# A change to a kernel

A Trainium2 kernel in raw Bass. Each change is traced through the code before it is run; then its result is given, and at the end why.

## The inputs

From the reference program:

~~~python
kernel_name = 'mk_xattn_ffn_d1_seqx_r8_0a059a'
~~~

The reference program's inputs, by name, type and shape:

~~~text
x: float32 [4, 256, 256]
ctx_1024: float32 [4, 256, 128]
L0_xattn_in_proj_w: float32 [256, 128]
L0_xattn_conv_w: float32 [256, 4]
L0_xattn_conv_b: float32 [256]
L0_xattn_x_proj_w: float32 [40, 256]
L0_xattn_dt_proj_w: float32 [256, 8]
L0_xattn_dt_proj_b: float32 [256]
L0_xattn_A_log: float32 [256, 16]
L0_xattn_D: float32 [256]
L0_ffn_Wg: float32 [256, 8]
L0_ffn_w1: float32 [8, 256, 1024]
L0_ffn_w2: float32 [8, 1024, 256]
~~~

## The kernel

This version passes the check below. Parts that the changes do not touch are left out, as marked.

~~~python
from contextlib import ExitStack
import numpy as np
import concourse.bass as bass
from concourse import mybir
F32 = mybir.dt.float32
F32R = mybir.dt.float32r
BF16 = mybir.dt.bfloat16
U32 = mybir.dt.uint32
ALU = mybir.AluOpType
ACT = mybir.ActivationFunctionType
AX = mybir.AxisListType
P = 128
B, L, DM = 4, 256, 256
DC = 128
DI, DS, TAPS, DR = 256, 16, 4, 8
EC = DI // P
T = B * L
TILES = T // P
HALVES = 2
HT = T // HALVES
HTILES = HT // P
HB = B // HALVES
NE, TOPK, DFF = 8, 2, 1024
CAP = (5 * T * TOPK // NE + 3) // 4
SLOTS = NE * CAP
ET = (CAP + P - 1) // P
EROWS = [min(P, CAP - t * P) for t in range(ET)]
FC = DFF // P
KC = DM // P
ROW = DM + 2
NROWS = T * TOPK
DROPPED = 8192.0
EPS = 1e-5
CB, DTB, DSK, ALOG, NCH = 0, 1, 2, 3, 3 + DS
CID, CTRI, CDST = 0, P, 2 * P
CIOTA = CDST + TILES * TOPK
NCONST = CIOTA + NE
BC = 2 * DS
XPC = 3 * BC + DR
WP = 4
FP = FC // WP
RING = 4
SUMS = 2
AHEAD = RING + 1
PROJ, DELTA, ZTURN, TURN, LOGIT, COUNT = 3, 5, 8, 2, 4, 9
SILU = RING + 1
def halves(hb):
    return slice(hb * HT, (hb + 1) * HT)
def build(nc, x, ctx_t, inproj_t, xproj_t, dtproj_t, conv_w, chan, wg, w1, w2, consts, sel, out):
    xe_dram = nc.dram_tensor("expert_rows", [SLOTS, ROW], F32, kind="Internal").ap()
    res_dram = nc.dram_tensor("result_rows", [NROWS, DM], F32, kind="Internal").ap()
    last_dram = nc.dram_tensor("last_rows", [T, DM], F32, kind="Internal").ap()
    with ExitStack() as ctx:
        def alloc(stack, name, shape, dt=F32):
            return stack.enter_context(nc.sbuf_tensor(name, shape, dt))
        def sb(name, shape, dt=F32):
            return alloc(ctx, name, shape, dt)
        cst = sb("cst", [P, NCONST])
# ... lines 59 to 62 left out
        w1raw = sb("w1raw", [P, KC, DFF])
        w2raw = sb("w2raw", [P, FC, DM])
        w1hi = sb("w1hi", [P, KC, DFF], F32R)
        w1lo = sb("w1lo", [P, KC, DFF], F32R)
# ... lines 67 to 92 left out
        multi = sb("multi", [P, TILES, NE], BF16)
        pos = sb("pos", [P, TILES, TOPK])
        slot = sb("slot", [P, TILES, TOPK])
        sloti = sb("sloti", [P, TILES, TOPK], U32)
        gates = sb("gates", [P, NE * ET, 1])
        dst = sb("dst", [P, NE * ET, 1], U32)
        scan_mem = ExitStack()
        def sm(name, shape, dt=F32):
            return alloc(scan_mem, name, shape, dt)
        xnat = sm("xnat", [P, TILES, DM])
        zst = sm("zst", [P, TILES, DM])
        xrow = sm("xrow", [P, TILES, TOPK, ROW])
        inps = sm("inps", [P, DI])
        cwb = sm("cwb", [P, TAPS, DI])
        ctxs = sm("ctxs", [P, T])
        xps = sm("xps", [P, EC, XPC])
        dtps = sm("dtps", [3 * BC + DR, DI])
        dtlo = sm("dtlo", [3 * BC + DR, T])
        u = sm("u", [P, EC, T])
        delta = sm("delta", [P, EC, T])
# ... lines 113 to 116 left out
        spr = [sm(f"spr{i}", [P, EC, HT]) for i in range(HALVES)]
        bsb = [sm(f"bsb{i}", [P, HT]) for i in range(RING)]
        dbu = [sm(f"dbu{i}", [P, EC, HT]) for i in range(RING)]
        da = [sm(f"da{i}", [P, EC, HT]) for i in range(RING)]
        h = [sm(f"h{i}", [P, EC, HT]) for i in range(RING)]
        hc = [sm(f"hc{i}", [P, EC, HT]) for i in range(2)]
        zs = w2raw
        spe, spl = [hc[0], w1raw[:, 0, :]], [dbu[0], w1raw[:, 1, :]]
        spe[1], spl[1] = [a.rearrange("p (c t) -> p c t", c=EC) for a in (spe[1], spl[1])]
        xnt = spr[0]
        scan_mem.close()
        w2hi = sb("w2hi", [P, FC, DM], F32R)
        w2lo = sb("w2lo", [P, FC, DM], F32R)
        xe = sb("xe", [P, ET, ROW])
        xthi = sb("xthi", [P, KC, SLOTS], F32R)
        xtlo = sb("xtlo", [P, KC, SLOTS], F32R)
        hthi = sb("hthi", [P, FC, CAP], F32R)
        htlo = sb("htlo", [P, FC, CAP], F32R)
        eot = sb("eot", [P, KC, CAP])
        eo = sb("eo", [P, ET, DM])
        resl = sb("resl", [P, TOPK, TILES, DM])
        lastl = sb("lastl", [P, TILES, DM])
        over = sb("over", [P, ET, 1])
        lastd = sb("lastd", [P, ET, 1], U32)
        ps = ctx.enter_context(nc.psum_tensor("ps", [P, 8, HT], F32))
        y = ps[:, 0:2, :].rearrange("p b (t e) -> p (b t) e", e=DI)
        WORK, CBANK, BBANK = 2, 4, 6
        PBANK, DBANK = [BBANK, WORK], [WORK, WORK + 1, WORK + 1, WORK]
        s = {n: ctx.enter_context(nc.semaphore(n)) for n in (
            "ctx_in0 ctx_in1 inp_in x_in small_in sel_in w1_in w2_in xe_in fill_made xe_filled res_filled "
            "z_stats z_rstd z_scale zs_done zt_psum zt_done wg_psum wg_done "
            "cw_in ch_in cw_done conv_psum u_done xp_psum dtlo_done hi_done stack_done "
            "dt_psum sp_abs sp_exp sp_relu sp_sum sp_ln delta_done du_done a_exp a_done "
            "b_psum first_dbu b_done c_psum da_done scan_done dbu_done mult_done ysum_done "
            "y_half y_used x1_done ln_var ln_rstd ln_scale xn_done xt_psum xt_done lg_psum lg_done top_sub top_exp "
            "multi_done pos_psum pos_done gates_done slots_done scattered "
            "w1hi_done w1lo_done w2hi_done w2lo_done xet_psum xthi_done xtlo_done meta_done "
            "h_psum hthi_done htlo_done o_psum o_done r_psum r_act r_dve res_out "
            "res_in0 res_in1 last_in0 last_in1 last_in2 last_in3 last_out last_dst part_done sum_done out_done dve_step").split()}
        block = ctx.enter_context(nc.Block())
        @block.sync
        def _(sp):
            sp.dma_start(inps[:], inproj_t).then_inc(s["inp_in"], 16)
            for hb in range(HALVES):
                sp.dma_start(ctxs[:, halves(hb)], ctx_t[:, halves(hb)]).then_inc(s[f"ctx_in{hb}"], 16)
            sp.dma_start(xnat[:], x).then_inc(s["x_in"], 16)
            sp.dma_start(cst[:], consts).then_inc(s["small_in"], 16)
            sp.dma_start(dtps[3 * BC:3 * BC + DR, :], dtproj_t).then_inc(s["small_in"], 16)
            sp.dma_start(wgs[:], wg).then_inc(s["small_in"], 16)
            sp.dma_start(sels[:], sel).then_inc(s["sel_in"], 16)
            sp.wait_ge(s["fill_made"], 1)
            sp.dma_start(xe_dram.rearrange("(t p) r -> p t r", p=P),
                         fill[:, None, :].to_broadcast([P, SLOTS // P, ROW])).then_inc(s["xe_filled"], 16)
            sp.dma_start(res_dram.rearrange("(t p) r -> p t r", p=P),
                         fill[:, None, 0:DM].to_broadcast([P, NROWS // P, DM])).then_inc(s["res_filled"], 16)
            sp.dma_start(last_dram.rearrange("(t p) r -> p t r", p=P),
                         fill[:, None, 0:DM].to_broadcast([P, TILES, DM])).then_inc(s["res_filled"], 16)
            sp.wait_ge(s["zt_psum"], TILES // 2)
            sp.dma_start(w2raw[:], w2[0]).then_inc(s["w2_in"], 16)
            sp.wait_ge(s["delta_done"], EC * HALVES)
            sp.dma_start(w1raw[:], w1[0]).then_inc(s["w1_in"], 16)
            def rows_in(e):
                sp.dma_start(xe[:, 0:2, :], xe_dram[e * CAP:e * CAP + 2 * P].rearrange("(t p) r -> p t r", p=P)).then_inc(s["xe_in"], 16)
                sp.dma_start(xe[0:EROWS[2], 2, :], xe_dram[e * CAP + 2 * P:(e + 1) * CAP]).then_inc(s["xe_in"], 16)
            sp.wait_ge(s["scattered"], 16 * TILES * TOPK)
            rows_in(0)
            for e in range(1, NE):
                sp.wait_ge(s["w1hi_done"], WP * e)
                sp.wait_ge(s["w1lo_done"], WP * e)
                sp.dma_start(w1raw[:], w1[e]).then_inc(s["w1_in"], 16)
                sp.wait_ge(s["xet_psum"], e)
                sp.wait_ge(s["meta_done"], 2 * e)
                rows_in(e)
                sp.wait_ge(s["w2hi_done"], WP * e)
                sp.wait_ge(s["w2lo_done"], WP * e)
                sp.dma_start(w2raw[:], w2[e]).then_inc(s["w2_in"], 16)
            sp.wait_ge(s["res_out"], 16 * (NE - 1) * ET)
            for q in range(2):
                for k in range(TOPK):
                    rows = res_dram[k * T + q * HT:k * T + (q + 1) * HT]
                    sp.dma_start(resl[:, k, 4 * q:4 * q + 4, :], rows.rearrange("(t p) d -> p t d", p=P)
                                 ).then_inc(s[f"res_in{q}"], 16)
            sp.wait_ge(s["last_out"], 16 * ET)
            for q in range(4):
                sp.dma_start(lastl[:, 2 * q:2 * q + 2, :],
                             last_dram[q * 2 * P:(q + 1) * 2 * P].rearrange("(t p) d -> p t d", p=P)
                             ).then_inc(s[f"last_in{q}"], 16)
            for q in range(4):
                sp.wait_ge(s["sum_done"], q + 1)
                sp.dma_start(out[q * 2 * P:(q + 1) * 2 * P].rearrange("(t p) d -> p t d", p=P),
                             x1[:, 2 * q:2 * q + 2, :]).then_inc(s["out_done"], 16)
            sp.wait_ge(s["out_done"], 64)
        @block.gpsimd
        def _(pool):
# ... lines 211 to 219 left out
            def max_plus_exp(hb):
                for c in range(EC):
                    pool.wait_ge(s["sp_relu"], hb * EC + c + 1)
                    pool.wait_ge(s["sp_exp"], hb * EC + c + 1)
                    nc.gpsimd.tensor_tensor(spr[hb][:, c, :], spr[hb][:, c, :], spe[hb][:, c, :], ALU.add
                                            ).then_inc(s["sp_sum"], 1)
            def delta_u(hb, chunks):
                for c in chunks:
                    pool.wait_ge(s["delta_done"], EC * hb + c + 1)
                    nc.gpsimd.tensor_tensor(du[:, c, halves(hb)], delta[:, c, halves(hb)],
                                            u[:, c, halves(hb)], ALU.mult).then_inc(s["du_done"], 1)
            def step(hb, g, r):
                pool.wait_ge(s["b_done"], g + 1)
                pool.wait_ge(s["scan_done"], g + 1)
                nc.gpsimd.tensor_tensor(dbu[r][:], du[:, :, halves(hb)],
                                        bsb[r][:, None, :].to_broadcast([P, EC, HT]), ALU.mult
                                        ).then_inc(s["dbu_done"], 1)
            def steps(hb, lo, hi):
                with pool.Fori(lo, hi) as i:
                    for r in range(RING):
                        step(hb, RING * i + r, r)
            def row_rstd(hb):
                tiles = slice(hb * HTILES, (hb + 1) * HTILES)
                pool.wait_ge(s["ln_var"], hb + 1)
                nc.gpsimd.tensor_tensor(rx[:, tiles], vx[:, tiles], nhalf[:, tiles], ALU.pow
                                        ).then_inc(s["ln_rstd"], 1)
            def send(hb):
                pool.wait_ge(s["gates_done"], hb + 1)
                pool.wait_ge(s["slots_done"], hb + 1)
                for j in range(hb * HTILES, (hb + 1) * HTILES):
                    pool.wait_ge(s["xn_done"], j + 1)
                    for k in range(TOPK):
                        nc.gpsimd.indirect_dma_start(
                            xe_dram, bass.IndirectOffsetOnAxis(ap=sloti[:, j, k:k + 1], axis=0),
                            xrow[:, j, k, :], None, bounds_check=SLOTS - 1, oob_is_err=False
                        ).then_inc(s["scattered"], 16)
            max_plus_exp(0)
            delta_u(0, [0])
            pool.wait_ge(s["du_done"], EC)
            for g in range(1, RING):
                step(0, g, g)
            steps(0, 1, 3)
            max_plus_exp(1)
            steps(0, 3, 4)
            delta_u(1, range(EC))
            pool.wait_ge(s["du_done"], EC * HALVES)
            steps(1, 4, 6)
            row_rstd(0)
            steps(1, 6, 8)
            pool.wait_ge(s["xe_filled"], 16)
            send(0)
            row_rstd(1)
            send(1)
            pool.wait_ge(s["res_filled"], 32)
            def send_results(e):
                last = e == NE - 1
                for t in range(ET):
                    if t < 2:
                        pool.wait_ge(s["r_act"], 2 * e + t + 1)
                    else:
                        pool.wait_ge(s["r_dve"], e + 1)
                    rows = lastd[0:EROWS[t], t, :] if last else dst[0:EROWS[t], e * ET + t, :]
                    if last and t == 0:
                        pool.wait_ge(s["last_dst"], 2)
                    nc.gpsimd.indirect_dma_start(
                        last_dram if last else res_dram, bass.IndirectOffsetOnAxis(ap=rows, axis=0),
                        eo[0:EROWS[t], t, :], None, bounds_check=(T if last else NROWS) - 1, oob_is_err=False
                    ).then_inc(s["last_out" if last else "res_out"], 16)
            for e in range(NE):
                pool.wait_ge(s["w2_in"], 16 * (e + 1))
                for m in range(WP):
                    fs = slice(m * FP, (m + 1) * FP)
                    pool.wait_ge(s["w2hi_done"], WP * e + m + 1)
                    nc.gpsimd.tensor_tensor(w2lo[:, fs, :], w2raw[:, fs, :], w2hi[:, fs, :].bitcast(F32),
                                            ALU.subtract).then_inc(s["w2lo_done"], 1)
                if e >= 1:
                    send_results(e - 1)
            send_results(NE - 1)
        @block.scalar
        def _(act):
            act.dma_start(cwb[:], conv_w[None, :, :].to_broadcast([P, TAPS, DI])).then_inc(s["cw_in"], 16)
            act.dma_start(ch[:], chan).then_inc(s["ch_in"], 16)
            act.dma_start(xps[:], xproj_t).then_inc(s["small_in"], 16)
            def conv_silu(hb):
                for c in range(EC):
                    act.wait_ge(s["conv_psum"], hb * EC + c + 1)
                    nc.scalar.activation(u[:, c, halves(hb)], ps[:, WORK + c, :], ACT.Silu,
                                         bias=ch[:, c, CB:CB + 1]).then_inc(s["u_done"], 1)
# ... lines 308 to 317 left out
            def z_silu(tiles):
                for j in tiles:
                    ins = nc.scalar.activation(zs[:, j, :], xnat[:, j, :], ACT.Silu,
                                               bias=nmz[:, j:j + 1], scale=rz[:, j:j + 1])
                ins.then_inc(s["zs_done"], 1)
# ... lines 323 to 348 left out
            def z_turned(m):
                act.wait_ge(s["zt_psum"], m + 1)
                nc.scalar.activation(zst[:, 2 * m:2 * m + 2, :],
                                     ps[:, WORK + m % 2, :].rearrange("p (j d) -> p j d", j=2), ACT.Copy
                                     ).then_inc(s["zt_done"], 1)
# ... lines 354 to 361 left out
            def b_copies(last):
                while copied[0] <= min(last, HALVES * DS - 1):
                    b_copy(copied[0])
                    copied[0] += 1
# ... lines 366 to 375 left out
            def x1_turned(hb, m):
                act.wait_ge(s["xt_psum"], 2 * hb + m + 1)
                nc.scalar.activation(xnt[:, :, m * 2 * P:(m + 1) * 2 * P],
                                     ps[:, WORK + m, :].rearrange("p (c t) -> p c t", c=KC),
                                     ACT.Copy).then_inc(s["xt_done"], 1)
            def logits_out(hb, m):
                act.wait_ge(s["lg_psum"], 2 * hb + m + 1)
                nc.scalar.activation(lg[:, hb * HTILES + 2 * m:hb * HTILES + 2 * m + 2, :],
                                     ps[:, WORK + m, 0:2 * NE].rearrange("p (t e) -> p t e", e=NE),
                                     ACT.Copy).then_inc(s["lg_done"], 1)
            def counts_out(hb):
                act.wait_ge(s["pos_psum"], hb + 1)
                nc.scalar.activation(cum[:], ps[:, WORK, 0:HTILES * NE].rearrange("p (t e) -> p t e", e=NE),
                                     ACT.Copy).then_inc(s["pos_done"], 1)
            def normalise(j):
                act.wait_ge(s["ln_scale"], j // HTILES + 1)
                nc.scalar.activation(xrow[:, j, :, 0:DM],
                                     x1[:, j:j + 1, :].to_broadcast([P, TOPK, DM]), ACT.Identity,
                                     bias=nmx[:, j:j + 1], scale=rx[:, j:j + 1]).then_inc(s["xn_done"], 1)
            def top_exp(hb):
                act.wait_ge(s["top_sub"], hb + 1)
                tiles = slice(hb * HTILES, (hb + 1) * HTILES)
                nc.scalar.activation(etop[:, tiles, :], etop[:, tiles, :], ACT.Exp).then_inc(s["top_exp"], 1)
            act.wait_ge(s["a_done"], 2)
            for g in range(HALVES * DS):
                if g == 0:
                    b_copies(0)
                decay(g)
                b_copies(g + 2)
                if g == SILU:
# ... lines 406 to 425 left out
                if n == COUNT:
                    counts_out(0)
                if LOGIT + 2 <= n < LOGIT + 2 + HTILES:
                    normalise(n - LOGIT - 2)
                if n == COUNT:
                    top_exp(0)
            z_silu(range(HTILES, TILES))
            nc.scalar.activation(warm[:], nhalf[:], ACT.Exp)
            z_turned(2)
            z_turned(3)
            x1_turned(1, 0)
            x1_turned(1, 1)
            logits_out(1, 0)
            logits_out(1, 1)
            normalise(HTILES)
            normalise(HTILES + 1)
            top_exp(1)
            counts_out(1)
            normalise(HTILES + 2)
            normalise(HTILES + 3)
            def split_w1(e, m):
                cols = slice(m * FP * P, (m + 1) * FP * P)
                act.wait_ge(s["w1_in"], 16 * (e + 1))
                act.wait_ge(s["h_psum"], FC * e)
                nc.scalar.activation(w1hi[:, :, cols], w1raw[:, :, cols], ACT.Copy
                                     ).then_inc(s["w1hi_done"], 1)
            def split_w2(e, m):
                fs = slice(m * FP, (m + 1) * FP)
                act.wait_ge(s["w2_in"], 16 * (e + 1))
                act.wait_ge(s["o_psum"], e)
                nc.scalar.activation(w2hi[:, fs, :], w2raw[:, fs, :], ACT.Copy).then_inc(s["w2hi_done"], 1)
            def rows_hi(e):
                act.wait_ge(s["xet_psum"], e + 1)
                nc.scalar.activation(xthi[:, :, bass.ds(e * CAP, CAP)], ps[:, 6:8, 0:CAP], ACT.Copy
                                     ).then_inc(s["xthi_done"], 1)
            def hidden_hi(e, f):
                act.wait_ge(s["h_psum"], e * FC + f + 1)
                nc.scalar.activation(hthi[:, f, :], ps[:, f % 4, 0:CAP], ACT.Relu).then_inc(s["hthi_done"], 1)
            def gated_rows(e):
                act.wait_ge(s["r_psum"], e + 1)
                act.wait_ge(s["res_out"], 16 * ET * e)
                for t in range(2):
                    nc.scalar.activation(eo[:, t, :], ps[:, 6, t * DM:(t + 1) * DM], ACT.Copy,
                                         scale=gates[:, bass.ds(e * ET + t, 1), 0]).then_inc(s["r_act"], 1)
            def expert(e, first, last):
                for f in range(FC):
                    hidden_hi(e, f)
                    if f < WP:
                        split_w2(e, f)
                    if f == 3 and not first:
                        gated_rows(e - 1)
                if not last:
                    rows_hi(e + 1)
                    for m in range(WP):
                        split_w1(e + 1, m)
                act.wait_ge(s["o_psum"], e + 1)
                nc.scalar.activation(eot[:], ps[:, 4:6, 0:CAP], ACT.Copy).then_inc(s["o_done"], 1)
            for m in range(WP):
                split_w1(0, m)
            rows_hi(0)
            expert(0, True, False)
            with act.Fori(1, NE - 1) as e:
                expert(e, False, False)
            expert(NE - 1, False, True)
            gated_rows(NE - 1)
        @block.tensor
        def _(pe):
# ... lines 493 to 528 left out
            def c_cast(hb, g, n, par):
                pe.wait_ge(s["mult_done"], RING + g - SUMS + 1)
                nc.tensor.matmul(ps[:, CBANK + par, :], sels[:, bass.ds((DS + n) * P, P)],
                                 stack[:, halves(hb)], start=True, stop=True).then_inc(s["c_psum"], 1)
# ... lines 533 to 590 left out
            def step(hb, n, par):
                g = hb * DS + n
                for cast, lead in ((c_cast, 1), (b_cast, AHEAD)):
                    if not isinstance(n, int) or n + lead < DS:
                        cast(hb, g + lead, n + lead, (par + lead) % SUMS)
                    elif hb + 1 < HALVES:
                        cast(hb + 1, g + lead, n + lead - DS, (par + lead) % SUMS)
                if not isinstance(n, int) or n > 0 or hb > 0:
                    if isinstance(n, int) and n == 0:
                        state_sum(g - 1, 1 - par, last=True)
                    else:
                        state_sum(g - 1, 1 - par)
# ... lines 603 to 673 left out
            def split_mm(out_, hi_a, lo_a, hi_b, lo_b, start, stop):
                nc.tensor.matmul(out_, hi_a, hi_b, start=start, stop=False)
                nc.tensor.matmul(out_, hi_a, lo_b, start=False, stop=False)
                return nc.tensor.matmul(out_, lo_a, hi_b, start=False, stop=stop)
            def turn_rows(e):
                pe.wait_ge(s["xe_in"], 32 * (e + 1))
                for c in range(KC):
                    for t in range(ET):
                        ins = nc.tensor.transpose(ps[:, 6 + c, t * P:t * P + EROWS[t]],
                                                  xe[0:EROWS[t], t, c * P:(c + 1) * P],
                                                  cst[0:EROWS[t], CID:CID + EROWS[t]])
                ins.then_inc(s["xet_psum"], 1)
            def turn_results(e):
                pe.wait_ge(s["o_done"], e + 1)
                for t in range(ET):
                    for c in range(KC):
                        ins = nc.tensor.transpose(
                            ps[0:EROWS[t], 6 + t // 2, (t % 2) * DM + c * P:(t % 2) * DM + (c + 1) * P],
                            eot[:, c, t * P:t * P + EROWS[t]], ident)
                ins.then_inc(s["r_psum"], 1)
            def expert(e, first, last):
                pe.wait_ge(s["xthi_done"], e + 1)
                pe.wait_ge(s["xtlo_done"], e + 1)
                slots = bass.ds(e * CAP, CAP)
                for f in range(FC):
                    if f % FP == 0:
                        pe.wait_ge(s["w1hi_done"], WP * e + f // FP + 1)
                        pe.wait_ge(s["w1lo_done"], WP * e + f // FP + 1)
                    if f >= 4:
                        pe.wait_ge(s["htlo_done"], e * FC + f - 3)
                    fs = slice(f * P, (f + 1) * P)
                    for c in range(KC):
                        ins = split_mm(ps[:, f % 4, 0:CAP], w1hi[:, c, fs], w1lo[:, c, fs],
                                       xthi[:, c, slots], xtlo[:, c, slots], c == 0, c == KC - 1)
                    ins.then_inc(s["h_psum"], 1)
                    if f == 1 and not first:
                        turn_results(e - 1)
                if not last:
                    if not first:
                        pe.wait_ge(s["r_act"], 2 * e)
                        pe.wait_ge(s["r_dve"], e)
                    turn_rows(e + 1)
                pe.wait_ge(s["o_done"], e)
                for f in range(FC):
                    if f % FP == 0:
                        pe.wait_ge(s["w2hi_done"], WP * e + f // FP + 1)
                        pe.wait_ge(s["w2lo_done"], WP * e + f // FP + 1)
                    pe.wait_ge(s["htlo_done"], e * FC + f + 1)
                    for c in range(KC):
                        cs = slice(c * P, (c + 1) * P)
                        ins = split_mm(ps[:, 4 + c, 0:CAP], w2hi[:, f, cs], w2lo[:, f, cs],
                                       hthi[:, f, :], htlo[:, f, :], f == 0, f == FC - 1)
                ins.then_inc(s["o_psum"], 1)
            pe.wait_ge(s["scattered"], 16 * TILES * TOPK)
            pe.wait_ge(s["w1hi_done"], WP)
            for _ in range(7):
                nc.tensor.matmul(ps[:, 4, :], w1hi[:, 0, 0:P], w1hi[:, 0, 0:HT], start=True, stop=True)
            turn_rows(0)
            expert(0, True, False)
            with pe.Fori(1, NE - 1) as e:
                expert(e, False, False)
            expert(NE - 1, False, True)
            pe.wait_ge(s["r_act"], 2 * (NE - 1))
            turn_results(NE - 1)
        @block.vector
        def _(dve):
            linked = [0]
            def link(ins):
                linked[0] += 1
                ins.then_inc(s["dve_step"], 1)
                dve.wait_ge(s["dve_step"], linked[0])
            dve.wait_ge(s["inp_in"], 16)
            dve.wait_ge(s["cw_in"], 16)
            nc.vector.tensor_tensor(cwb[:], cwb[:], inps[:, None, :].to_broadcast([P, TAPS, DI]), ALU.mult
                                    ).then_inc(s["cw_done"], 1)
            dve.sem_inc(s["mult_done"], RING)
            for r in range(RING):
                nc.vector.memset(da[r][:].rearrange("p c (b l) -> p (c b) l", l=L)[:, :, 0:1], 0.0
                                 ).then_inc(s["scan_done"], 1)
            dve.wait_ge(s["x_in"], 16)
# ... lines 754 to 758 left out
            link(ins)
            nc.vector.tensor_scalar(vz[:], mvz[:, :, 1], EPS, None, ALU.add).then_inc(s["z_stats"], 1)
            dve.wait_ge(s["z_rstd"], 1)
            nc.vector.scalar_tensor_tensor(out=nmz[:], in0=mvz[:, :, 0], scalar=-1.0, in1=rz[:],
                                           op0=ALU.mult, op1=ALU.mult).then_inc(s["z_scale"], 1)
            dve.wait_ge(s["wg_psum"], 1)
            nc.vector.scalar_tensor_tensor(
                out=wgs[:], in0=ps[:, 0:1, 0:NE].to_broadcast([P, KC, NE]), scalar=-1.0 / DM, in1=wgs[:],
                op0=ALU.mult, op1=ALU.add).then_inc(s["wg_done"], 1)
            def parts(hb):
                cols = halves(hb)
# ... lines 770 to 791 left out
                    nc.vector.tensor_tensor(d, spl[hb][:, c, :], d, ALU.add).then_inc(s["delta_done"], 1)
# ... lines 793 to 816 left out
            def mult(g, r):
                dve.wait_ge(s["scan_done"], g + RING + 1)
                dve.wait_ge(s["c_psum"], g + 1)
                dve.wait_ge(s["ysum_done"], g + 1)
                bank = CBANK + r % SUMS
                nc.vector.tensor_tensor(hc[r % SUMS][:], h[r][:],
                                        ps[:, bank:bank + 1, :].to_broadcast([P, EC, HT]),
                                        ALU.mult).then_inc(s["mult_done"], 1)
            def step(g, r):
                scan(g + 1, (r + 1) % RING)
                mult(g, r)
# ... lines 828 to 831 left out
            def gate_y(hb, m):
                tiles = slice(hb * HTILES + 2 * m, hb * HTILES + 2 * m + 2)
                return nc.vector.tensor_tensor(x1[:, tiles, :], y[:, 2 * m:2 * m + 2, :], zst[:, tiles, :],
                                               ALU.mult)
# ... lines 836 to 839 left out
            def variance(hb):
                tiles = slice(hb * HTILES, (hb + 1) * HTILES)
                dve.wait_ge(s["x1_done"], 2 * hb + 2)
                for j in range(hb * HTILES, (hb + 1) * HTILES):
                    ins = nc.vector.bn_stats(stats[:, j, :], x1[:, j, :])
                link(ins)
                for j in range(hb * HTILES, (hb + 1) * HTILES):
                    ins = nc.vector.bn_aggr(mvx[:, j, :], stats[:, j, :])
                link(ins)
                nc.vector.tensor_scalar(vx[:, tiles], mvx[:, tiles, 1], EPS, None, ALU.add
                                        ).then_inc(s["ln_var"], 1)
# ... lines 851 to 877 left out
            def place(hb):
                tiles = slice(hb * HTILES, (hb + 1) * HTILES)
                dve.wait_ge(s["top_exp"], hb + 1)
                link(nc.vector.tensor_reduce(rsum[:, tiles], etop[:, tiles, :], AX.X, ALU.add))
                link(nc.vector.reciprocal(rsum[:, tiles], rsum[:, tiles]))
                nc.vector.tensor_tensor(xrow[:, tiles, :, DM], etop[:, tiles, 0:TOPK],
                                        rsum[:, tiles, None].to_broadcast([P, HTILES, TOPK]), ALU.mult
                                        ).then_inc(s["gates_done"], 1)
                dve.wait_ge(s["pos_done"], hb + 1)
                link(nc.vector.tensor_tensor(ohc[:, tiles, :, :], oh[:, tiles, :, :],
                                             cum[:, :, None, :].to_broadcast([P, HTILES, TOPK, NE]), ALU.mult))
                link(nc.vector.tensor_reduce(pos[:, tiles, :], ohc[:, tiles, :, :], AX.X, ALU.add))
                link(nc.vector.scalar_tensor_tensor(out=slot[:, tiles, :], in0=topf[:, tiles, :],
                                                    scalar=float(CAP), in1=pos[:, tiles, :],
                                                    op0=ALU.mult, op1=ALU.add))
                link(nc.vector.tensor_scalar(pos[:, tiles, :], pos[:, tiles, :], float(CAP), DROPPED,
                                             ALU.is_ge, ALU.mult))
                nc.vector.tensor_tensor(sloti[:, tiles, :], slot[:, tiles, :], pos[:, tiles, :], ALU.add
                                        ).then_inc(s["slots_done"], 1)
            dve.wait_ge(s["delta_done"], EC)
            nc.vector.tensor_tensor(du[:, 1, halves(0)], delta[:, 1, halves(0)], u[:, 1, halves(0)],
                                    ALU.mult).then_inc(s["du_done"], 1)
            dve.wait_ge(s["du_done"], EC)
            dve.wait_ge(s["b_done"], 1)
            nc.vector.tensor_tensor(dbu[0][:], du[:, :, halves(0)],
                                    bsb[0][:, None, :].to_broadcast([P, EC, HT]), ALU.mult
# ... lines 904 to 924 left out
            choose(0)
            steps(6, 7)
            place(0)
            for r in range(RING - 1):
                step(2 * DS - RING + r, r)
            mult(2 * DS - 1, RING - 1)
            dve.wait_ge(s["zt_done"], 4)
            dve.wait_ge(s["y_half"], HALVES)
            link(gate_y(1, 0))
            add_x(1, 0)
            dve.wait_ge(s["ysum_done"], HALVES * DS + SUMS)
            link(gate_y(1, 1))
            add_x(1, 1)
            variance(1)
            choose(1)
            place(1)
            def low_w1(e, m):
                cols = slice(m * FP * P, (m + 1) * FP * P)
                dve.wait_ge(s["w1hi_done"], WP * e + m + 1)
                nc.vector.tensor_tensor(w1lo[:, :, cols], w1raw[:, :, cols], w1hi[:, :, cols].bitcast(F32),
                                        ALU.subtract).then_inc(s["w1lo_done"], 1)
            def rows_lo(e):
                slots = bass.ds(e * CAP, CAP)
                dve.wait_ge(s["xe_in"], 32 * (e + 1))
                for t0, t1, rows in ((0, 2, P), (2, 3, EROWS[2])):
                    tiles = bass.ds(e * ET + t0, t1 - t0)
                    nc.vector.tensor_copy(gates[0:rows, tiles, :], xe[0:rows, t0:t1, DM:DM + 1])
                    nc.vector.tensor_copy(dst[0:rows, tiles, :], xe[0:rows, t0:t1, DM + 1:ROW]
                                          ).then_inc(s["meta_done"], 1)
                dve.wait_ge(s["xthi_done"], e + 1)
                nc.vector.tensor_tensor(xtlo[:, :, slots], ps[:, 6:8, 0:CAP], xthi[:, :, slots].bitcast(F32),
                                        ALU.subtract).then_inc(s["xtlo_done"], 1)
            def hidden_lo(e, f):
                dve.wait_ge(s["hthi_done"], e * FC + f + 1)
                nc.vector.scalar_tensor_tensor(out=htlo[:, f, :], in0=ps[:, f % 4, 0:CAP], scalar=0.0,
                                               in1=hthi[:, f, :].bitcast(F32), op0=ALU.max,
                                               op1=ALU.subtract).then_inc(s["htlo_done"], 1)
            def gated_rows(e):
                t = ET - 1
                dve.wait_ge(s["r_psum"], e + 1)
                dve.wait_ge(s["res_out"], 16 * ET * e)
                nc.vector.tensor_scalar(eo[0:EROWS[t], t, :], ps[0:EROWS[t], 7, 0:DM],
                                        gates[0:EROWS[t], bass.ds(e * ET + t, 1), 0], None, ALU.mult
                                        ).then_inc(s["r_dve"], 1)
            def expert(e, first, last):
                for f in range(FC):
                    hidden_lo(e, f)
                    if f == 3 and not first:
                        gated_rows(e - 1)
                if not last:
                    rows_lo(e + 1)
                    for m in range(WP):
                        low_w1(e + 1, m)
            for m in range(WP):
                low_w1(0, m)
            rows_lo(0)
            expert(0, True, False)
            with dve.Fori(1, NE - 1) as e:
                expert(e, False, False)
            for t0, t1, rows in ((0, 2, P), (2, 3, EROWS[2])):
                number = xe[0:rows, t0:t1, DM + 1:ROW]
# ... lines 986 to 991 left out
            for q in range(2):
                dve.wait_ge(s[f"res_in{q}"], 16 * TOPK)
                for k in range(TOPK):
                    tiles = slice(4 * q, 4 * q + 4)
                    if k:
                        dve.wait_ge(s["part_done"], TOPK * q + k)
                    nc.vector.tensor_tensor(x1[:, tiles, :], x1[:, tiles, :], resl[:, k, tiles, :], ALU.add
                                            ).then_inc(s["part_done"], 1)
# ... lines 1000 to 1005 left out
def kernel(x, ctx_1024, L0_xattn_in_proj_w, L0_xattn_conv_w, L0_xattn_conv_b, L0_xattn_x_proj_w,
# ... lines 1007 to 1011 left out
    def by_chunk(a):
        a = np.asarray(a)
        return a.reshape(a.shape[0] // P, P, -1).transpose(1, 0, 2)
    x_proj = np.asarray(L0_xattn_x_proj_w).T
    chan = np.concatenate([np.asarray(a).reshape(DI, -1) for a in (
        L0_xattn_conv_b, L0_xattn_dt_proj_b, L0_xattn_D, L0_xattn_A_log)], axis=1)
    consts = np.zeros((P, NCONST), np.float32)
# ... lines 1019 to 1024 left out
    sel = np.zeros((3, BC, BC, P), ml_dtypes.bfloat16)
    for n in range(BC):
        sel[:, n, n, :] = 1.0
    arrays = {
# ... lines 1029 to 1033 left out
        "conv_w": np.asarray(L0_xattn_conv_w).reshape(DI, TAPS).T,
        "chan": by_chunk(chan),
        "wg": by_chunk(L0_ffn_Wg),
        "w1": np.asarray(L0_ffn_w1).reshape(NE, KC, P, DFF).transpose(0, 2, 1, 3),
        "w2": np.asarray(L0_ffn_w2).reshape(NE, FC, P, DM).transpose(0, 2, 1, 3),
        "consts": consts,
        "sel": sel.reshape(3 * BC, BC * P),
    }
    nc = bacc.Bacc("TRN2", target_bir_lowering=False, num_devices=1)
    ins, feed = {}, {}
    for name, a in arrays.items():
        a = np.ascontiguousarray(a)
        feed["in_" + name] = a
        ins[name] = nc.dram_tensor("in_" + name, a.shape, mybir.dt.from_np(a.dtype), kind="ExternalInput").ap()
    out = nc.dram_tensor("out", [T, DM], F32, kind="ExternalOutput").ap()
    build(nc, out=out, **ins)
# ... lines 1050 to 1052 left out
~~~

## The check

Each version is built for the chip and then run in the instruction-level simulator with its race detector on. The run must end, and the outputs must be finite and agree with the reference within bounds. A version can fail by a data race, a semaphore race, a deadlock, NaN or inf, wrong values, a read of memory that it has not written, or a refusal by the build. The simulator fills memory that was never written with NaN and refuses most reads of bytes that still belong to an earlier tile.

## Change 1, to the kernel above

~~~diff
--- before.py
+++ after.py
@@ -46,7 +46,8 @@
 SILU = RING + 1
 def halves(hb):
     return slice(hb * HT, (hb + 1) * HT)
-def build(nc, x, ctx_t, inproj_t, xproj_t, dtproj_t, conv_w, chan, wg, w1, w2, consts, sel, out):
+def build(nc, x, ctx_t, inproj_t, xproj_t, dtproj_t, conv_w, chan, wg, w1, w2, consts, slot_numbers, sel,
+          out):
     xe_dram = nc.dram_tensor("expert_rows", [SLOTS, ROW], F32, kind="Internal").ap()
     res_dram = nc.dram_tensor("result_rows", [NROWS, DM], F32, kind="Internal").ap()
     last_dram = nc.dram_tensor("last_rows", [T, DM], F32, kind="Internal").ap()
@@ -96,14 +97,16 @@
         sloti = sb("sloti", [P, TILES, TOPK], U32)
         gates = sb("gates", [P, NE * ET, 1])
         dst = sb("dst", [P, NE * ET, 1], U32)
+        xe = sb("xe", [P, ET, ROW])
+        meta0 = sb("meta0", [P, ET, 2])
+        numbers = sb("numbers", [P, CAP])
         scan_mem = ExitStack()
         def sm(name, shape, dt=F32):
             return alloc(scan_mem, name, shape, dt)
+        xrow = sm("xrow", [P, TILES, TOPK, ROW])
+        proj = sm("proj", [P, (1 + TAPS) * DI])
         xnat = sm("xnat", [P, TILES, DM])
         zst = sm("zst", [P, TILES, DM])
-        xrow = sm("xrow", [P, TILES, TOPK, ROW])
-        inps = sm("inps", [P, DI])
-        cwb = sm("cwb", [P, TAPS, DI])
         ctxs = sm("ctxs", [P, T])
         xps = sm("xps", [P, EC, XPC])
         dtps = sm("dtps", [3 * BC + DR, DI])
@@ -120,22 +123,24 @@
         da = [sm(f"da{i}", [P, EC, HT]) for i in range(RING)]
         h = [sm(f"h{i}", [P, EC, HT]) for i in range(RING)]
         hc = [sm(f"hc{i}", [P, EC, HT]) for i in range(2)]
+        inps = proj[:, 0:DI]
+        cwb = proj[:, DI:].rearrange("p (k d) -> p k d", d=DI)
+        takes = proj[:, 0:HTILES * CAP].rearrange("p (t n) -> p t n", n=CAP)
         zs = w2raw
         spe, spl = [hc[0], w1raw[:, 0, :]], [dbu[0], w1raw[:, 1, :]]
         spe[1], spl[1] = [a.rearrange("p (c t) -> p c t", c=EC) for a in (spe[1], spl[1])]
         xnt = spr[0]
         scan_mem.close()
+        resl = sb("resl", [P, TOPK, TILES, DM])
+        lastl = sb("lastl", [P, TILES, DM])
         w2hi = sb("w2hi", [P, FC, DM], F32R)
         w2lo = sb("w2lo", [P, FC, DM], F32R)
-        xe = sb("xe", [P, ET, ROW])
         xthi = sb("xthi", [P, KC, SLOTS], F32R)
         xtlo = sb("xtlo", [P, KC, SLOTS], F32R)
         hthi = sb("hthi", [P, FC, CAP], F32R)
         htlo = sb("htlo", [P, FC, CAP], F32R)
         eot = sb("eot", [P, KC, CAP])
         eo = sb("eo", [P, ET, DM])
-        resl = sb("resl", [P, TOPK, TILES, DM])
-        lastl = sb("lastl", [P, TILES, DM])
         over = sb("over", [P, ET, 1])
         lastd = sb("lastd", [P, ET, 1], U32)
         ps = ctx.enter_context(nc.psum_tensor("ps", [P, 8, HT], F32))
@@ -149,14 +154,14 @@
             "dt_psum sp_abs sp_exp sp_relu sp_sum sp_ln delta_done du_done a_exp a_done "
             "b_psum first_dbu b_done c_psum da_done scan_done dbu_done mult_done ysum_done "
             "y_half y_used x1_done ln_var ln_rstd ln_scale xn_done xt_psum xt_done lg_psum lg_done top_sub top_exp "
-            "multi_done pos_psum pos_done gates_done slots_done scattered "
+            "multi_done pos_psum pos_done gates_done slots_done scattered0 scattered1 takes_done numbers_in meta_in "
             "w1hi_done w1lo_done w2hi_done w2lo_done xet_psum xthi_done xtlo_done meta_done "
             "h_psum hthi_done htlo_done o_psum o_done r_psum r_act r_dve res_out "
             "res_in0 res_in1 last_in0 last_in1 last_in2 last_in3 last_out last_dst part_done sum_done out_done dve_step").split()}
         block = ctx.enter_context(nc.Block())
         @block.sync
         def _(sp):
-            sp.dma_start(inps[:], inproj_t).then_inc(s["inp_in"], 16)
+            sp.dma_start(inps, inproj_t).then_inc(s["inp_in"], 16)
             for hb in range(HALVES):
                 sp.dma_start(ctxs[:, halves(hb)], ctx_t[:, halves(hb)]).then_inc(s[f"ctx_in{hb}"], 16)
             sp.dma_start(xnat[:], x).then_inc(s["x_in"], 16)
@@ -178,14 +183,22 @@
             def rows_in(e):
                 sp.dma_start(xe[:, 0:2, :], xe_dram[e * CAP:e * CAP + 2 * P].rearrange("(t p) r -> p t r", p=P)).then_inc(s["xe_in"], 16)
                 sp.dma_start(xe[0:EROWS[2], 2, :], xe_dram[e * CAP + 2 * P:(e + 1) * CAP]).then_inc(s["xe_in"], 16)
-            sp.wait_ge(s["scattered"], 16 * TILES * TOPK)
+            sp.dma_start(numbers[:], slot_numbers).then_inc(s["numbers_in"], 16)
+            sp.wait_ge(s["scattered0"], 16 * HTILES * TOPK)
             rows_in(0)
             for e in range(1, NE):
                 sp.wait_ge(s["w1hi_done"], WP * e)
                 sp.wait_ge(s["w1lo_done"], WP * e)
                 sp.dma_start(w1raw[:], w1[e]).then_inc(s["w1_in"], 16)
+                if e == 1:
+                    sp.wait_ge(s["scattered1"], 16 * HTILES * TOPK)
+                    sp.dma_start(meta0[:, 0:2, :], xe_dram[0:2 * P, DM:ROW].rearrange("(t p) r -> p t r", p=P)
+                                 ).then_inc(s["meta_in"], 16)
+                    sp.dma_start(meta0[0:EROWS[2], 2, :], xe_dram[2 * P:CAP, DM:ROW]
+                                 ).then_inc(s["meta_in"], 16)
                 sp.wait_ge(s["xet_psum"], e)
-                sp.wait_ge(s["meta_done"], 2 * e)
+                if e > 1:
+                    sp.wait_ge(s["meta_done"], 2 * e)
                 rows_in(e)
                 sp.wait_ge(s["w2hi_done"], WP * e)
                 sp.wait_ge(s["w2lo_done"], WP * e)
@@ -252,7 +265,7 @@
                         nc.gpsimd.indirect_dma_start(
                             xe_dram, bass.IndirectOffsetOnAxis(ap=sloti[:, j, k:k + 1], axis=0),
                             xrow[:, j, k, :], None, bounds_check=SLOTS - 1, oob_is_err=False
-                        ).then_inc(s["scattered"], 16)
+                        ).then_inc(s[f"scattered{hb}"], 16)
             max_plus_exp(0)
             delta_u(0, [0])
             pool.wait_ge(s["du_done"], EC)
@@ -269,6 +282,7 @@
             pool.wait_ge(s["xe_filled"], 16)
             send(0)
             row_rstd(1)
+            pool.wait_ge(s["xe_in"], 32)
             send(1)
             pool.wait_ge(s["res_filled"], 32)
             def send_results(e):
@@ -297,7 +311,7 @@
             send_results(NE - 1)
         @block.scalar
         def _(act):
-            act.dma_start(cwb[:], conv_w[None, :, :].to_broadcast([P, TAPS, DI])).then_inc(s["cw_in"], 16)
+            act.dma_start(cwb, conv_w[None, :, :].to_broadcast([P, TAPS, DI])).then_inc(s["cw_in"], 16)
             act.dma_start(ch[:], chan).then_inc(s["ch_in"], 16)
             act.dma_start(xps[:], xproj_t).then_inc(s["small_in"], 16)
             def conv_silu(hb):
@@ -396,6 +410,12 @@
                 act.wait_ge(s["top_sub"], hb + 1)
                 tiles = slice(hb * HTILES, (hb + 1) * HTILES)
                 nc.scalar.activation(etop[:, tiles, :], etop[:, tiles, :], ACT.Exp).then_inc(s["top_exp"], 1)
+            def split_w1(e, m):
+                cols = slice(m * FP * P, (m + 1) * FP * P)
+                act.wait_ge(s["w1_in"], 16 * (e + 1))
+                act.wait_ge(s["h_psum"], FC * e)
+                nc.scalar.activation(w1hi[:, :, cols], w1raw[:, :, cols], ACT.Copy
+                                     ).then_inc(s["w1hi_done"], 1)
             act.wait_ge(s["a_done"], 2)
             for g in range(HALVES * DS):
                 if g == 0:
@@ -429,6 +449,8 @@
                     normalise(n - LOGIT - 2)
                 if n == COUNT:
                     top_exp(0)
+            for m in range(WP):
+                split_w1(0, m)
             z_silu(range(HTILES, TILES))
             nc.scalar.activation(warm[:], nhalf[:], ACT.Exp)
             z_turned(2)
@@ -443,12 +465,6 @@
             counts_out(1)
             normalise(HTILES + 2)
             normalise(HTILES + 3)
-            def split_w1(e, m):
-                cols = slice(m * FP * P, (m + 1) * FP * P)
-                act.wait_ge(s["w1_in"], 16 * (e + 1))
-                act.wait_ge(s["h_psum"], FC * e)
-                nc.scalar.activation(w1hi[:, :, cols], w1raw[:, :, cols], ACT.Copy
-                                     ).then_inc(s["w1hi_done"], 1)
             def split_w2(e, m):
                 fs = slice(m * FP, (m + 1) * FP)
                 act.wait_ge(s["w2_in"], 16 * (e + 1))
@@ -480,8 +496,6 @@
                         split_w1(e + 1, m)
                 act.wait_ge(s["o_psum"], e + 1)
                 nc.scalar.activation(eot[:], ps[:, 4:6, 0:CAP], ACT.Copy).then_inc(s["o_done"], 1)
-            for m in range(WP):
-                split_w1(0, m)
             rows_hi(0)
             expert(0, True, False)
             with act.Fori(1, NE - 1) as e:
@@ -708,13 +722,15 @@
                     ins.then_inc(s["h_psum"], 1)
                     if f == 1 and not first:
                         turn_results(e - 1)
-                if not last:
-                    if not first:
-                        pe.wait_ge(s["r_act"], 2 * e)
-                        pe.wait_ge(s["r_dve"], e)
+                if not last and not first:
+                    pe.wait_ge(s["r_act"], 2 * e)
+                    pe.wait_ge(s["r_dve"], e)
                     turn_rows(e + 1)
-                pe.wait_ge(s["o_done"], e)
+                if not first:
+                    pe.wait_ge(s["o_done"], e)
                 for f in range(FC):
+                    if first and f == 4:
+                        turn_rows(1)
                     if f % FP == 0:
                         pe.wait_ge(s["w2hi_done"], WP * e + f // FP + 1)
                         pe.wait_ge(s["w2lo_done"], WP * e + f // FP + 1)
@@ -724,11 +740,24 @@
                         ins = split_mm(ps[:, 4 + c, 0:CAP], w2hi[:, f, cs], w2lo[:, f, cs],
                                        hthi[:, f, :], htlo[:, f, :], f == 0, f == FC - 1)
                 ins.then_inc(s["o_psum"], 1)
-            pe.wait_ge(s["scattered"], 16 * TILES * TOPK)
             pe.wait_ge(s["w1hi_done"], WP)
-            for _ in range(7):
+            for _ in range(6):
                 nc.tensor.matmul(ps[:, 4, :], w1hi[:, 0, 0:P], w1hi[:, 0, 0:HT], start=True, stop=True)
-            turn_rows(0)
+            pe.wait_ge(s["xe_in"], 32)
+            for c in range(KC):
+                for t in range(ET):
+                    nc.tensor.matmul(ps[:, 6 + c, t * P:t * P + EROWS[t]],
+                                     xe[0:EROWS[t], t, c * P:(c + 1) * P],
+                                     cst[0:EROWS[t], CID:CID + EROWS[t]], start=(t == 0), stop=False,
+                                     skip_group_check=True)
+            for t in range(HTILES):
+                pe.wait_ge(s["takes_done"], t + 1)
+                pe.wait_ge(s["xn_done"], HTILES + t + 1)
+                for c in range(KC):
+                    ins = nc.tensor.matmul(ps[:, 6 + c, 0:CAP], xrow[:, HTILES + t, 0, c * P:(c + 1) * P],
+                                           takes[:, t, :], start=False, stop=(t == HTILES - 1),
+                                           skip_group_check=True)
+            ins.then_inc(s["xet_psum"], 1)
             expert(0, True, False)
             with pe.Fori(1, NE - 1) as e:
                 expert(e, False, False)
@@ -744,7 +773,7 @@
                 dve.wait_ge(s["dve_step"], linked[0])
             dve.wait_ge(s["inp_in"], 16)
             dve.wait_ge(s["cw_in"], 16)
-            nc.vector.tensor_tensor(cwb[:], cwb[:], inps[:, None, :].to_broadcast([P, TAPS, DI]), ALU.mult
+            nc.vector.tensor_tensor(cwb, cwb, inps[:, None, :].to_broadcast([P, TAPS, DI]), ALU.mult
                                     ).then_inc(s["cw_done"], 1)
             dve.sem_inc(s["mult_done"], RING)
             for r in range(RING):
@@ -894,6 +923,11 @@
                                              ALU.is_ge, ALU.mult))
                 nc.vector.tensor_tensor(sloti[:, tiles, :], slot[:, tiles, :], pos[:, tiles, :], ALU.add
                                         ).then_inc(s["slots_done"], 1)
+            def low_w1(e, m):
+                cols = slice(m * FP * P, (m + 1) * FP * P)
+                dve.wait_ge(s["w1hi_done"], WP * e + m + 1)
+                nc.vector.tensor_tensor(w1lo[:, :, cols], w1raw[:, :, cols], w1hi[:, :, cols].bitcast(F32),
+                                        ALU.subtract).then_inc(s["w1lo_done"], 1)
             dve.wait_ge(s["delta_done"], EC)
             nc.vector.tensor_tensor(du[:, 1, halves(0)], delta[:, 1, halves(0)], u[:, 1, halves(0)],
                                     ALU.mult).then_inc(s["du_done"], 1)
@@ -928,6 +962,8 @@
             for r in range(RING - 1):
                 step(2 * DS - RING + r, r)
             mult(2 * DS - 1, RING - 1)
+            for m in range(WP):
+                low_w1(0, m)
             dve.wait_ge(s["zt_done"], 4)
             dve.wait_ge(s["y_half"], HALVES)
             link(gate_y(1, 0))
@@ -938,19 +974,19 @@
             variance(1)
             choose(1)
             place(1)
-            def low_w1(e, m):
-                cols = slice(m * FP * P, (m + 1) * FP * P)
-                dve.wait_ge(s["w1hi_done"], WP * e + m + 1)
-                nc.vector.tensor_tensor(w1lo[:, :, cols], w1raw[:, :, cols], w1hi[:, :, cols].bitcast(F32),
-                                        ALU.subtract).then_inc(s["w1lo_done"], 1)
+            def metas(e, first):
+                if first:
+                    dve.wait_ge(s["meta_in"], 32)
+                else:
+                    dve.wait_ge(s["xe_in"], 32 * (e + 1))
+                for t0, t1, rows in ((0, 2, P), (2, 3, EROWS[2])):
+                    tiles = bass.ds(e * ET + t0, t1 - t0)
+                    two = meta0[0:rows, t0:t1, :] if first else xe[0:rows, t0:t1, DM:ROW]
+                    nc.vector.tensor_copy(gates[0:rows, tiles, :], two[:, :, 0:1])
+                    nc.vector.tensor_copy(dst[0:rows, tiles, :], two[:, :, 1:2]
+                                          ).then_inc(s["meta_done"], 1)
             def rows_lo(e):
                 slots = bass.ds(e * CAP, CAP)
-                dve.wait_ge(s["xe_in"], 32 * (e + 1))
-                for t0, t1, rows in ((0, 2, P), (2, 3, EROWS[2])):
-                    tiles = bass.ds(e * ET + t0, t1 - t0)
-                    nc.vector.tensor_copy(gates[0:rows, tiles, :], xe[0:rows, t0:t1, DM:DM + 1])
-                    nc.vector.tensor_copy(dst[0:rows, tiles, :], xe[0:rows, t0:t1, DM + 1:ROW]
-                                          ).then_inc(s["meta_done"], 1)
                 dve.wait_ge(s["xthi_done"], e + 1)
                 nc.vector.tensor_tensor(xtlo[:, :, slots], ps[:, 6:8, 0:CAP], xthi[:, :, slots].bitcast(F32),
                                         ALU.subtract).then_inc(s["xtlo_done"], 1)
@@ -971,12 +1007,25 @@
                     hidden_lo(e, f)
                     if f == 3 and not first:
                         gated_rows(e - 1)
+                if first:
+                    metas(0, True)
                 if not last:
+                    metas(e + 1, False)
                     rows_lo(e + 1)
                     for m in range(WP):
                         low_w1(e + 1, m)
-            for m in range(WP):
-                low_w1(0, m)
+            dve.wait_ge(s["slots_done"], HALVES)
+            dve.wait_ge(s["numbers_in"], 16)
+            tiles = slice(HTILES, TILES)
+            link(nc.vector.tensor_tensor(slot[:, tiles, :], slot[:, tiles, :], pos[:, tiles, :], ALU.add))
+            for t in range(HTILES):
+                ins = nc.vector.tensor_scalar(takes[:, t, :], numbers[:], slot[:, HTILES + t, 0:1], None,
+                                              ALU.is_equal)
+            link(ins)
+            for t in range(HTILES):
+                nc.vector.scalar_tensor_tensor(out=takes[:, t, :], in0=numbers[:],
+                                               scalar=slot[:, HTILES + t, 1:2], in1=takes[:, t, :],
+                                               op0=ALU.is_equal, op1=ALU.add).then_inc(s["takes_done"], 1)
             rows_lo(0)
             expert(0, True, False)
             with dve.Fori(1, NE - 1) as e:
@@ -1037,6 +1086,7 @@
         "w1": np.asarray(L0_ffn_w1).reshape(NE, KC, P, DFF).transpose(0, 2, 1, 3),
         "w2": np.asarray(L0_ffn_w2).reshape(NE, FC, P, DM).transpose(0, 2, 1, 3),
         "consts": consts,
+        "slot_numbers": np.broadcast_to(np.arange(CAP, dtype=np.float32), (P, CAP)),
         "sel": sel.reshape(3 * BC, BC * P),
     }
     nc = bacc.Bacc("TRN2", target_bir_lowering=False, num_devices=1)
~~~

### Trace

1. The hunks in order.
- Signature: `slot_numbers` is added.
- Allocation: `xe` moves ahead of `scan_mem`. New `meta0` [P,3,2] and `numbers` [P,320]. `xrow` and `proj` [P,1280] come first in `scan_mem`. `inps`, `cwb` and `takes` become views of `proj`. `resl` and `lastl` come first after the close.
- Semaphores: `scattered` splits into `scattered0`/`scattered1`; `takes_done`, `numbers_in` and `meta_in` are new.
- SP: loads `numbers`, reads expert 0's rows after half 0, reads `meta0` after half 1, and skips `meta_done` for e=1.
- Pool: increments `scattered{hb}` and waits `xe_in` 32 before `send(1)`.
- ACT: `cwb` loses `[:]`; `split_w1(0, m)` moves to just after the scan loop, before `z_silu(range(HTILES, TILES))`.
- PE: `turn_rows(1)` goes inside expert 0 at f=4; 6 warm matmuls; expert 0's rows are built in banks 6 and 7 by matmuls of `xe`, then of `xrow` with `takes`.
- DVE: `low_w1(0, m)` moves before the `zt_done` wait; `metas` is split from `rows_lo`; `takes` is built after `place(1)`.
- Host: `slot_numbers` is arange(320) per partition.

2. Sizes. CAP = (1280+3)//4 = 320, EROWS = 128, 128, 64. `takes` is 4*320 = 1280 elements, which equals (1+4)*256, the width of `proj`. `cwb` is `proj[:, 256:1280]`, 4*256. The views fit. Permanent growth is 3096 (`xe`) + 24 + 1280 = 4400 B per partition. Several buffers sit in left-out lines, so the total cannot be formed.

3. Overlay after `scan_mem.close()`. `xrow` is 8*2*258*4 = 16512 B, offsets 0 to 16512; `proj` runs to 21632, `xnat` to 29824, `zst` to 38016. `resl` covers 0 to 16384, `lastl` to 24576, `w2hi` to 32768, `w2lo` to 40960. Does a late `send(1)` DMA still read `xrow` when `resl` is loaded? SP passes `sp.wait_ge(s["scattered1"], 16 * HTILES * TOPK)` at e=1 (128 = 8 DMAs of 16) long before that load. `w2hi` is written by `split_w2(0,0)` after `hidden_hi(0,0)`, which needs `h_psum` 1, behind the whole of the new `xrow` matmuls. `xnat` and `zst` were consumed before `place(1)`. No overlap is left open here.

4. `takes` over `cwb`: can a conv matmul still read `cwb`? `conv_psum` leads to `u_done`, then delta, then the DVE chain, all before `choose(1)`. The order follows through those waits. The conv bodies are partly left out, but the printed `conv_silu` shows that link.

5. Scatter and reload of DRAM. `rows_in(0)` reads after `scattered0` 128; `send(1)` writes after `pool.wait_ge(s["xe_in"], 32)`, both parts of the load. Two increments of 16 give 32, all landed. `rows_in(1)` follows `scattered1` on SP. `meta0` is read by `metas(0, True)` after `meta_in` 32. These orders hold.

6. `rows_in(1)` overwrites `xe` after `xet_psum` 1. The only reader of expert 0's rows in `xe` is now PE, before that increment; DVE no longer reads gates from it. `xe_in` cannot reach 64 before then. For e=2 `meta_done` 4 counts both `metas(0)` and `metas(1)`. Closed.

7. PSUM banks 6 and 7. Matmul t=0 has `start=True`, clearing the whole bank's bits on all quadrants, as the PSUM page of the Trainium skill states. Tiles t=1 and 2 write new columns and overwrite; t=0's columns keep their bits. The `xrow` matmuls over 0:320 then add. `turn_rows(1)` inside expert 0 at f=4 writes banks 6 and 7 again: is expert 0's reading finished? `xthi_done` 1 and `xtlo_done` 1 were waited on at the start of `expert`. It also needs `xe_in` 64, whose SP prerequisites are `w1hi_done` 4, `w1lo_done` 4, `scattered1` and `xet_psum` 1, none dependent on f=4 or later.

8. Arithmetic of `takes`. The new DVE add gives slot + dropped offset; a kept slot n below 320 matches `numbers`, an expert 3 slot (960 up) does not, and a dropped one is at least 8192. `xrow[:, 4+t, 0, 0:256]` is the normalised row, identical for k=0 and 1. Unfilled rows of `xe` come from `fill`, loaded after `xe_filled` on Pool. Values look right.

9. Now the moved `split_w1(0, m)`. ACT order becomes: scan loop, `split_w1(0, 0..3)`, `z_silu(range(4, 8))`, `z_turned(2)`, `z_turned(3)`. The first does `act.wait_ge(s["w1_in"], 16)`; the `h_psum` wait is for 0. Who raises `w1_in`? To the first 16, only SP's `sp.dma_start(w1raw[:], w1[0])`. In front of it on SP stand, unchanged, `sp.wait_ge(s["zt_psum"], TILES // 2)` (value 4), the w2 load, and `delta_done` 4.

10. What does `zt_psum` 4 require? `z_turned(m)` waits for `m + 1`, so each of four turns counts one; turns 2 and 3 cover tiles 4 to 7. Their source is `zs`, that is `w2raw`, and tiles 4 to 7 of it are written by `z_silu(range(HTILES, TILES))`, the printed call behind `split_w1`. PE's `z_turn` is left out. Could it count 4 earlier? Then SP's w2 load, guarded by nothing but `zt_psum` 4, would write `w2raw` before ACT writes the same tiles as `zs` and before the turns read them. `split_w2` would then read SiLU values in place of w2 and z would be unordered. The buffer's use in the passing version thus demands that the fourth `zt_psum` follow that `z_silu`.

11. Before the change the chain was open-ended: `z_silu` ran first, then the turns, SP passed 4, w1 was loaded, and ACT split it at the end. After it: ACT waits on `w1_in` 16; SP waits on `zt_psum` 4; PE needs `zs_done` for tiles 4 to 7; that increment is behind ACT's wait. ACT executes its stream in order, so nothing passes the wait. The cycle does not depend on timing.

12. DVE joins it: `low_w1(0, 0)` waits `w1hi_done` 1, which ACT never raises. An early w1 load from elsewhere would break the cycle, but no hunk moves the w1 load or the `zt_psum` wait.

13. Weighing: the scatter split, the one-hot matmuls, the overlay and the `xe` reload all close. The ACT, SP and PE cycle is met on every schedule, after the scan loop and before any output. No finite wrong value or race is reached earlier in the printed lines. The space total is a minor uncertainty. The forecast is a hang, ACT on `w1_in` and SP on `zt_psum`.

Verdict before the run: it deadlocks (chance of passing: 4 in 100).

### Result

The version deadlocked.

~~~text
DeadlockException: Deadlock detected!
simulate(): machine quiescent with 45 timeline(s) still parked — deadlock:
  core 0 I-1572: parked on SemWait { wait: SyncWait { sync_type: semaphore, id: 115, ant_name: Some("zs_done"), wait_mode: sem_ge_imm, wait_value: Some(3), wait_reg: None }, receive_overhead_ns: 29 }
  core 0 I-2584: parked on SemWait { wait: SyncWait { sync_type: semaphore, id: 171, ant_name: Some("w1hi_done"), wait_mode: sem_ge_imm, wait_value: Some(1), wait_reg: None }, receive_overhead_ns: 7 }
~~~

## Trying a fix

Steps 9 to 12 found it: `zs_done` 3 fits the fourth-turn input that step 11 leaves behind ACT, and `w1hi_done` 1 is step 12's DVE wait. The repair must issue the second `z_silu` and both turn copies before ACT waits for w1.

~~~diff
--- before.py
+++ after.py
@@ -450,10 +450,10 @@
                 if n == COUNT:
                     top_exp(0)
-            for m in range(WP):
-                split_w1(0, m)
             z_silu(range(HTILES, TILES))
             nc.scalar.activation(warm[:], nhalf[:], ACT.Exp)
             z_turned(2)
             z_turned(3)
+            for m in range(WP):
+                split_w1(0, m)
             x1_turned(1, 0)
             x1_turned(1, 1)
~~~

After `z_turned(3)`, `zt_psum` has reached 4, so SP can load w2 and then w1, and ACT's wait on `w1_in` can be met. DVE's early `low_w1` then follows, with no ACT step before the split depending on it. No count or space changes. The risk is a fault hidden behind the hang, in the `takes` views or in left-out conv lines; the printed waits order those buffers, so a pass is likely. Chance of passing: 86 in 100.

The patched version passed the check.

The run confirms that the hang is gone in the simulator; the patched version was not run on a chip. The patch cures the fault and keeps the split ahead of `x1_turned(1, 0)`, giving up its place before the second half's `z_silu`. The cause's "must issue" is false: SP could load w1 ahead of its `zt_psum` wait, since `delta_done` needs nothing from those turns. Even with SP's order kept, `z_turned(3)` need not come before the split, because it waits for `zt_psum` 4 itself. The try rests on PE's left-out `z_turn` for what the turns wait on.

## Why change 1 failed

The rule comes from the code: each stream meets its waits in program order, so an increment cannot stand behind a wait that depends on it. Before the change the same SP order was safe, because ACT ran the second half's `z_silu` before any split. The Trainium skill's debugging page names unsatisfiable waits as a cause of hangs, so a chip would hang too (not run).

The trace in hindsight. The forecast was right. Steps 9 to 11 decided it, by the real cause; step 12 added the DVE wait that the message shows. Step 10 rested on the left-out `z_turn` for its link to the second `z_silu`, argued from the reuse of `w2raw`; the parked `zs_done` wait supports it. The two printed lines of the message show neither of the waits that step 13 forecasts, on `w1_in` and `zt_psum`; these follow from the printed code. Step 2's 4400 B is the growth while the scan buffers are allocated; after `scan_mem.close()`, `xe` was already allocated before the change, so the growth there is 1304 B. Step 4 leaned on conv bodies partly left out, and step 8 on the contents of `fill`, which are not printed. The patched version, which differs only in ACT's order, settles for the simulator the doubts about space, the overlay, the split scatter, the reload of `xe` and the `takes` matmuls.

To carry over. When work that waits for a load is moved earlier on one engine, list every wait in front of that load on its issuing queue, and check that none needs an increment that now stands behind the moved work.
